# A change to a kernel

A Trainium2 kernel in raw Bass. Each change is traced through the code before it is run; then its result is given, and at the end why.

## The kernel

This version passes the check below. Parts that the changes do not touch are left out, as marked.

~~~python
from collections import defaultdict
from contextlib import ExitStack
import concourse.bass as bass
from concourse import mybir
P = 128
F32 = mybir.dt.float32
F16 = mybir.dt.float16
I32 = mybir.dt.int32
ALU = mybir.AluOpType
ACT = mybir.ActivationFunctionType
AX = mybir.AxisListType
LN_EPS = 1e-5
ATT_EPS = 1e-5
HEADS = 16
# ... lines 15 to 24 stand in the diff
    D = E // HEADS
    T = 512
    TT = T // P
    BB = L // T
    NB = B * BB
    SL = FF // P
# ... lines 31 to 125 stand in the diff
        wg_hi, wg_lo = sb("wg_hi", [P, NC * P], F16), sb("wg_lo", [P, NC * P], F16)
        wu_hi, wu_lo = sb("wu_hi", [P, NC * P], F16), sb("wu_lo", [P, NC * P], F16)
        wd_hi, wd_lo = sb("wd_hi", [P, NC * P], F16), sb("wd_lo", [P, NC * P], F16)
        x_tok = sb("x_tok", [P, NB * TT, E])
        n_raw = NC * P
# ... lines 131 to 135 left out
        part, at = {}, 0
        for name, n in names:
            part[name] = arena[:, at:at + n]
            at += n
        ka, kl, qa, ql = part["k_act"], part["k_lin"], part["q_act"], part["q_lin"]
        v_T, rden, num = part["v_T"], part["rden"], part["num"]
# ... lines 142 to 153 stand in the diff
        mean_var = sb("mean_var", [P, 4, TT, 2])
        var_eps, rstd = sb("var_eps", [P, 4, TT]), sb("rstd", [P, 4, TT])
        minus_mean, shift = sb("minus_mean", [P, 4, TT]), sb("shift", [P, 4, TT])
        minus_half = sb("minus_half", [P, TT])
        ident, head_ones, ones = sb("ident", [P, P]), sb("head_ones", [P, P]), sb("ones", [P, P])
        max_diag = sb("max_diag", [P, P])
        watt_raw = [sb(f"w{w}_raw", [P, P]) for w in "qkvo"]
        watt_t = [sb(f"w{w}_T", [P, P]) for w in "qkvo"]
        watt_hi = [sb(f"w{w}_hi", [P, P], F16) for w in "qkv"]
        watt_lo = [sb(f"w{w}_lo", [P, P], F16) for w in "qkv"]
        bo_all = sb("bo_all", [P, P])
        warm = sb("warm", [P, TT])
        amax_part = sb("amax_part", [P, 3, NP])
        scal = sb("scal", [P, 40])
        def col(i):
            return scal[:, i:i + 1]
        amax_row, amax_all, pow2, scale, unscale = ([col(6 * k + i) for i in range(6)] for k in range(5))
# ... lines 171 to 178 stand in the diff
            if name not in sems:
                sems[name] = ctx.enter_context(nc.semaphore(name))
            return sems[name]
        x_rows = x_d.rearrange("b l e -> (b l) e")
        out_rows = out_d.rearrange("b l e -> (b l) e")
        def block_rows(rows, blk):
# ... lines 185 to 187 left out
        def x_flat(blk):
            return x_block(blk).rearrange("p t e -> p (t e)")
        def cols(j, n=T):
            return slice(j * n, (j + 1) * n)
# ... lines 192 to 195 left out
        def _(sp):
# ... lines 197 to 215 left out
            for n in range(FIRST, LAST):
                for kind, i in sp_at[n]:
                    if kind == "store_k":
                        sp.wait_ge(sem("phi_k"), BB * (i + 1))
                        sp.dma_start(rep_d[i, 0, :, :], ka).then_inc(sem("store_k"), 16)
                    elif kind == "store_q":
                        sp.wait_ge(sem("phi_q"), BB * (i + 1))
                        sp.dma_start(rep_d[i, 1, :, :], qa).then_inc(sem("store_q"), 16)
                    elif kind == "k_rep":
                        b, d = divmod(i, D)
                        sp.wait_ge(sem("store_k"), 16 * (b + 1))
                        if i >= NR:
                            sp.wait_ge(sem("k_v"), BB * (i - NR + 1))
                        src = rep_d[b, 0, :, :].rearrange("(h d) t -> h d t", d=D)[:, d:d + 1, :]
                        sp.dma_start(ring("k_rep", i), src.to_broadcast([HEADS, D, L])).then_inc(sem(f"k_rep{i % NR}"), 16)
                    elif kind == "q_rep":
                        b, d = divmod(i, D)
                        sp.wait_ge(sem("store_q"), 16 * (b + 1))
                        if i >= NR:
                            sp.wait_ge(sem("q_state"), i - NR + 1)
                        src = rep_d[b, 1, :, :].rearrange("(h d) t -> h d t", d=D)[:, d:d + 1, :]
                        sp.dma_start(ring("q_rep", i), src.to_broadcast([HEADS, D, L])).then_inc(sem(f"q_rep{i % NR}"), 16)
                    elif kind == "out":
                        blk = segs[i][1]
                        sp.wait_ge(sem("resid"), i + 1)
                        sp.dma_start(block_rows(out_rows, blk), x_block(blk)).then_inc(sem("out"), 16)
# ... lines 242 to 308 stand in the diff
                if 0 <= n - LAG < NU:
                    down(n - LAG)
                if n == 0:
                    spread(DN)
                for kind, i in pe_at[n]:
                    if kind == "norm_T":
# ... lines 315 to 397 stand in the diff
                act.activation(hi[:, cols(x, FF)], raw[:, cols(x, FF)], ACT.Copy, scale=scale[k]).then_inc(sem(f"w{w}_hi"), 1)
            def silu(n):
# ... lines 400 to 422 stand in the diff
                    if kind == "wg_hi":
                        weight_high("g", wg_hi, raw_g, G, i)
                    elif kind == "wu_hi":
                        weight_high("u", wu_hi, raw_u, U, i)
# ... lines 427 to 452 stand in the diff
                        if b:
# ... lines 454 to 475 stand in the diff
                        act.activation(ka[:, :], ka[:, :], ACT.Exp).then_inc(sem("exp_k"), 1)
                        act.wait_ge(sem("q_evac"), BB * (i + 1))
                        act.activation(qa[:, :], qa[:, :], ACT.Exp).then_inc(sem("exp_q"), 1)
                    elif kind == "den_evac":
                        b, j = divmod(i, BB)
# ... lines 481 to 491 stand in the diff
                                       ).then_inc(sem("watt_hi"), 1)
        @block.vector
        def _(dve):
            def norm_stats(blk, k, out):
                for t in range(TT):
                    made = dve.bn_stats(stats[:, k, t, :], x_tok[:, blk * TT + t, :])
                made.then_inc(sem(out), 1)
            def norm_aggr(k, done, value, out):
                dve.wait_ge(sem(done), value)
                for t in range(TT):
                    made = dve.bn_aggr(mean_var[:, k, t, :], stats[:, k, t, :])
# ... lines 503 to 509 stand in the diff
                step = n_raw // NP
                dve.tensor_reduce(amax_part[:, k, i:i + 1], raw[:, cols(i, step)], AX.X, ALU.max,
                                  apply_absolute_value=True).then_inc(sem(f"w{w}_max"), 1)
            def whole_max(w, k):
                dve.wait_ge(sem(f"w{w}_max"), NP)
                dve.tensor_reduce(amax_row[k], amax_part[:, k, :], AX.X, ALU.max).then_inc(sem("w_row"), 1)
            def diagonal(k):
                dve.wait_ge(sem("w_row"), k + 1)
                if k:
# ... lines 519 to 525 stand in the diff
                dve.tensor_scalar(pow2[k].bitcast(I32), amax_all[k].bitcast(I32), EXP_MASK, None, ALU.bitwise_and
                                  ).then_inc(sem("chain"), 1)
                chain[0] += 1
                dve.wait_ge(sem("chain"), chain[0])
                dve.tensor_scalar(unscale[k], pow2[k], 2.0 ** -60, 2.0 ** -W_EXP, ALU.max, ALU.mult
# ... lines 531 to 533 left out
                dve.reciprocal(scale[k], unscale[k]).then_inc(sem(out), 1)
            def weight_scale(k):
                dve.wait_ge(sem("spread"), k + 1)
                take_scale(k, "w_scale")
            def weight_low(w, hi, lo, raw, k, x):
                dve.wait_ge(sem(f"w{w}_hi"), x + 1)
                dve.scalar_tensor_tensor(lo[:, cols(x, FF)], raw[:, cols(x, FF)], scale[k], hi[:, cols(x, FF)],
                                         ALU.mult, ALU.subtract).then_inc(sem(f"w{w}_lo"), 1)
# ... lines 542 to 551 stand in the diff
            norm_aggr(0, "stats", 1, "aggr")
            for i in range(NP):
                piece_max("g", raw_g, G, i)
            whole_max("g", G)
            xn_low(0)
            dve.wait_ge(sem("pool_const"), 1)
# ... lines 558 to 568 left out
            dve.tensor_scalar(h_scale, scale[G], 2.0 ** -H_EXP, None, ALU.mult).then_inc(sem("h_scale"), 1)
            dve.wait_ge(sem("w_scale"), 2)
# ... lines 571 to 574 left out
                piece_max("d", raw_d, DN, i)
            whole_max("d", DN)
            diagonal(DN)
            dve.wait_ge(sem("h_scale"), 1)
# ... lines 579 to 589 stand in the diff
                    dve.wait_ge(sem("w_scale"), 3)
                    dve.wait_ge(sem("gu_unscale"), 1)
                    dve.tensor_tensor(out_scale, gu_unscale, unscale[DN], ALU.mult).then_inc(sem("out_scale"), 1)
                elif n == 3:
                    weight_low("d", wd_hi, wd_lo, raw_d, DN, 0)
                for kind, i in dve_at[n]:
# ... lines 596 to 601 left out
                    elif kind == "stats":
                        f, blk = segs[i]
                        if f == 1:
                            dve.wait_ge(sem(f"x_in{blk}"), 16)
                        else:
                            dve.wait_ge(sem("att_resid"), blk + 1)
                        norm_stats(blk, i % 2, "stats")
                    elif kind == "aggr":
                        norm_aggr(i % 2, "stats", i + 1, "aggr")
                    elif kind == "xn_lo":
                        xn_low(i)
# ... lines 613 to 619 stand in the diff
                        norm_stats(i, 2 + i % 2, "att_stats")
                    elif kind == "att_aggr":
# ... lines 622 to 628 stand in the diff
                        j = i % BB
                        dve.scalar_tensor_tensor(ka[:, cols(j)], ka[:, cols(j)], 1.0, kl[:, cols(j)], ALU.min, ALU.add
                                                 ).then_inc(sem("phi_k"), 1)
                    elif kind == "phi_q":
                        dve.wait_ge(sem("exp_q"), i // BB + 1)
                        j = i % BB
                        dve.scalar_tensor_tensor(qa[:, cols(j)], qa[:, cols(j)], 1.0, ql[:, cols(j)], ALU.min, ALU.add
                                                 ).then_inc(sem("phi_q"), 1)
                    elif kind == "z_scan":
                        j = i % BB
                        dve.wait_ge(sem("phi_k"), i + 1)
                        if j:
                            dve.wait_ge(sem("z_scan"), i)
                        first = kl[:, j * T - 1:j * T] if j else 0.0
# ... lines 643 to 654 stand in the diff
                        dve.tensor_tensor(ring("kv", i) if d else num, ring("q_rep", i), ring("kv", i), ALU.mult
                                          ).then_inc(sem("q_state"), 1)
                    elif kind == "recip":
                        b, d = divmod(i, D)
                        dve.wait_ge(sem("den_evac"), BB * b + d // TT + 1)
                        dve.reciprocal(rden[:, cols(d, P)], rden[:, cols(d, P)]).then_inc(sem("recip"), 1)
                    elif kind == "att_out":
                        b, j = divmod(i, BB)
                        dve.wait_ge(sem("num_add"), added(b * D + D - 1) - BB + j + 1)
                        dve.wait_ge(sem("recip"), D * b + TT * (j + 1))
                        dve.tensor_tensor(num[:, cols(j)], num[:, cols(j)], rden[:, cols(j)], ALU.mult
                                          ).then_inc(sem("att_out"), 1)
# ... lines 667 to 673 stand in the diff
                                          ).then_inc(sem("watt_row"), 1)
                        dve.wait_ge(sem("watt_row"), i + 1)
                        if i:
                            dve.wait_ge(sem("watt_spread"), i)
                        else:
                            dve.wait_ge(sem("spread"), 3)
                        dve.tensor_scalar(max_diag[:, :], ident[:, :], amax_row[Q + i], None, ALU.mult
                                          ).then_inc(sem("watt_diag"), 1)
                    elif kind == "watt_scale":
                        dve.wait_ge(sem("watt_spread"), i + 1)
                        take_scale(Q + i, "watt_scale")
                    elif kind == "watt_lo":
# ... lines 686 to 691 stand in the diff
                pool.wait_ge(sem(done), value)
                pool.tensor_scalar(var_eps[:, k, :], mean_var[:, k, :, 1], LN_EPS, None, ALU.add).then_inc(sem("var_eps"), 1)
                steps[0] += 1
                pool.wait_ge(sem("var_eps"), steps[0])
                pool.tensor_tensor(rstd[:, k, :], var_eps[:, k, :], minus_half[:, :], ALU.pow).then_inc(sem("rstd"), 1)
                pool.tensor_scalar(minus_mean[:, k, :], mean_var[:, k, :, 0], -1.0, None, ALU.mult
                                   ).then_inc(sem("minus_mean"), 1)
                pool.wait_ge(sem("rstd"), steps[0])
                pool.wait_ge(sem("minus_mean"), steps[0])
                pool.tensor_tensor(shift[:, k, :], minus_mean[:, k, :], rstd[:, k, :], ALU.mult).then_inc(sem(out), 1)
            steps = [0]
            pool.memset(ident[:, :], 0.0).then_inc(sem("pool_zero"), 1)
            pool.memset(head_ones[:, :], 1.0).then_inc(sem("pool_one"), 1)
# ... lines 705 to 711 left out
            pool.affine_select(out=by_head, in_=by_head, compare_op=ALU.is_ge, fill=0.0,
                               base=0, pattern=[[-D, HEADS], [0, D]], channel_multiplier=1).then_inc(sem("pool_one"), 1)
            pool.wait_ge(sem("pool_one"), 2)
            pool.affine_select(out=by_head, in_=by_head, compare_op=ALU.is_ge, fill=0.0,
                               base=D - 1, pattern=[[D, HEADS], [0, D]], channel_multiplier=-1).then_inc(sem("pool_const"), 1)
            row_scale(0, "aggr", 1, "shift")
            for n in range(FIRST, LAST):
                for kind, i in pool_at[n]:
                    if kind == "rstd":
                        row_scale(i % 2, "aggr", i + 1, "shift")
                    elif kind == "att_rstd":
                        row_scale(2 + i % 2, "att_aggr", i + 1, "att_shift")
# ... lines 724 to 730 stand in the diff
                        j = i % BB
                        pool.wait_ge(sem("z_scan"), i + 1)
                        pool.wait_ge(sem("phi_q"), i + 1)
                        pool.tensor_tensor(ql[:, cols(j)], qa[:, cols(j)], kl[:, cols(j)], ALU.mult).then_inc(sem("q_z"), 1)
                    elif kind == "k_v":
                        b, d = divmod(i, D)
                        pool.wait_ge(sem(f"k_rep{i % NR}"), 16 * (i // NR + 1))
                        pool.wait_ge(sem("v_evac"), BB * (b + 1))
                        if i >= NR:
                            pool.wait_ge(sem("q_state"), i - NR + 1)
                            if (i - NR) % D:
                                pool.wait_ge(sem("num_add"), added(i - NR))
                        for j in range(BB):
                            pool.tensor_tensor(ring("kv", i)[:, cols(j)], ring("k_rep", i)[:, cols(j)], v_T[:, cols(j)],
                                               ALU.mult).then_inc(sem("k_v"), 1)
                    elif kind == "num_add":
                        pool.wait_ge(sem("q_state"), i + 1)
                        if i % D > 1:
                            pool.wait_ge(sem("num_add"), added(i - 1))
                        for j in range(BB):
                            pool.tensor_tensor(num[:, cols(j)], num[:, cols(j)], ring("kv", i)[:, cols(j)], ALU.add
                                               ).then_inc(sem("num_add"), 1)
# ... lines 753 to 770 left out
~~~

## The check

Each version is built for the chip and then run in the instruction-level simulator with its race detector on. The run must end, and the outputs must be finite and agree with the reference within bounds. A version can fail by a data race, a semaphore race, a deadlock, NaN or inf, wrong values, a read of memory that it has not written, or a refusal by the build. The simulator fills memory that was never written with NaN and refuses most reads of bytes that still belong to an earlier tile.

## Change 1, to the kernel above

~~~diff
--- before.py
+++ after.py
@@ -15,10 +15,10 @@
 W_EXP = 4
 H_EXP = 2 * (7 + W_EXP + 1) - 15
 EXP_MASK = 0x7F800000
-LAG = 6
-PACE = 8
+LAG = 4
+PACE = 12
+ATT_STEP = 104
 NORM_LEAD = 16
-ATT_LEN = 110
 def macaron_program(nc, x_d, wq_d, wk_d, wv_d, wo_d, bo_d, wg_d, wu_d, wd_d, out_d):
     B, L, E = x_d.shape
     X, _, FF = wg_d.shape
@@ -31,95 +31,114 @@
     NC = X * SL
     NP = 4
     assert E == P and BB == 2 and FF % P == 0 and L % T == 0 and X % NP == 0
-    order = [(1, 0), (1, 1), (1, 2)]
-    for b in range(3, B):
-        order += [(2, b - 3), (1, b)]
-    order += [(2, b) for b in range(B - 3, B)]
+    order = [(1, 0), (1, 1), (1, 2), (1, 3), (2, 0), (1, 4), (2, 1), (1, 5), (2, 2), (1, 6), (1, 7)]
+    order += [(2, b) for b in range(3, B)]
     segs = [(f, b * BB + j) for f, b in order for j in range(BB)]
     seg_of = {fb: s for s, fb in enumerate(segs)}
     NS = len(segs)
     NU = NS * NC
-    free_from = {b: NC * (seg_of[1, b * BB + BB - 1] + 1) + LAG + 5 for b in range(B)}
-    att_at = {B - 1: free_from[B - 1]}
-    for b in range(B - 2, -1, -1):
-        att_at[b] = max(att_at[b + 1] - ATT_LEN, free_from[b])
-    first_round = {b: att_at[b] + 32 for b in range(B)}
+    assert B == 8 and len(seg_of) == 2 * NB
     pe_at, act_at, dve_at, pool_at, sp_at = (defaultdict(list) for _ in range(5))
-    norm_at = {}
+    held = {}
+    def take(t, kind, i, units=2):
+        while any(t + k in held for k in range(units)):
+            t += 1
+        held.update({t + k: (kind, i) for k in range(units)})
+        pe_at[t].append((kind, i))
+        return t
     for s, (f, blk) in enumerate(segs):
-        at = norm_at[s] = NC * s - NORM_LEAD
-        if f == 2:
-            at = norm_at[s] = max(at, first_round[blk // BB] + PACE * D + 8)
+        at = NC * s - NORM_LEAD
         if s:
             dve_at[at].append(("stats", s))
             dve_at[at + 1].append(("aggr", s))
             pool_at[at + 1].append(("rstd", s))
-            act_at[at + 3].append(("norm", s))
-            pe_at[at + 7].append(("norm_T", s))
-            act_at[at + 8].append(("xn_hi", s))
-            dve_at[at + 9].append(("xn_lo", s))
-        end = NC * (s + 1) + LAG
-        act_at[end].append(("down_evac", s))
-        pe_at[end + 2].append(("out_T", s))
-        dve_at[end + 3].append(("resid", s))
+            for t in range(TT):
+                act_at[at + 3 + t].append(("norm", TT * s + t))
+            t = take(at + 7, "norm_T", s)
+            act_at[t + 1].append(("xn_hi", s))
+            dve_at[t + 1].append(("xn_lo", s))
+        t = take(NC * (s + 1) + LAG + 1, "out_T", s)
+        dve_at[t + 1].append(("resid", s))
         if f == 2:
-            sp_at[end + 4].append(("out", s))
+            sp_at[t + 2].append(("out", s))
+    for i, w in enumerate("qkvo"):
+        t = take(12 + 12 * i, "watt_T", i)
+        act_at[t + 1].append(("watt_copy", i))
+        if w != "o":
+            dve_at[t + 2].append(("watt_max", i))
+            t = take(t + 4, "watt_spread", i)
+            dve_at[t + 1].append(("watt_scale", i))
+            act_at[t + 3].append(("watt_hi", i))
+            dve_at[t + 4].append(("watt_lo", i))
+    first = NC * BB + LAG + 5
     for b in range(B):
-        at, t0 = att_at[b], first_round[b]
+        at = first + ATT_STEP * b
+        assert at >= NC * (seg_of[1, b * BB + BB - 1] + 1) + LAG + 4
+        t = at
         for j in range(BB):
-            a, u = b * BB + j, at + 8 * j
+            a, u = b * BB + j, at + 2 * j
             dve_at[u].append(("att_stats", a))
             dve_at[u + 1].append(("att_aggr", a))
             pool_at[u + 1].append(("att_rstd", a))
-            act_at[u + 3].append(("att_norm", a))
-            pool_at[u + 6].append(("x_bias", a))
-            pe_at[u + 7].append(("att_T", a))
-            act_at[u + 8].append(("xa_hi", a))
-            dve_at[u + 9].append(("xa_lo", a))
-            pe_at[u + 11].append(("proj_k", a))
-            act_at[u + 12].append(("k_evac", a))
-            pe_at[u + 13].append(("proj_q", a))
-            act_at[u + 14].append(("q_evac", a))
-            pe_at[at + 23 + 2 * j].append(("proj_v", a))
-            act_at[at + 24 + 2 * j].append(("v_evac", a))
-            dve_at[at + 25 + j].append(("phi_k", a))
-            dve_at[at + 27 + j].append(("phi_q", a))
-            dve_at[t0 - 1 + j].append(("z_scan", a))
-            pool_at[t0 + j].append(("q_z", a))
-            pe_at[t0 + 4 + 2 * j].append(("den", a))
-            act_at[t0 + 5 + 2 * j].append(("den_evac", a))
-            dve_at[t0 + PACE * D + 1 + 2 * j].append(("att_out", a))
-            pe_at[t0 + PACE * D + 5 + 2 * j].append(("wo", a))
-            dve_at[t0 + PACE * D + 6 + 2 * j].append(("att_resid", a))
-        act_at[at + 23].append(("exp", b))
-        sp_at[at + 27].append(("store_k", b))
-        sp_at[at + 29].append(("store_q", b))
+            for i in range(TT):
+                act_at[u + 3 + i].append(("att_norm", TT * a + i))
+            pool_at[u + 8].append(("x_bias", a))
+            t = take(max(t, u + 7), "att_T", a)
+            act_at[t + 1].append(("xa_hi", a))
+            dve_at[t + 1].append(("xa_lo", a))
+            t += 2
+        for j in range(BB):
+            a = b * BB + j
+            t = take(t, "proj_k", a)
+            act_at[t + 1].append(("k_evac", a))
+            t = take(t + 2, "proj_q", a)
+            act_at[t + 1].append(("q_evac", a))
+            t += 2
+        for j in range(BB):
+            t = take(t, "proj_v", b * BB + j)
+            act_at[t + 1].append(("v_evac", b * BB + j))
+            t += 2
+        act_at[t].append(("exp", b))
+        for j in range(BB):
+            a = b * BB + j
+            dve_at[t + 2 + j].append(("phi_k", a))
+            dve_at[t + 4 + j].append(("phi_q", a))
+            dve_at[t + 6 + 2 * j].append(("z_scan", a))
+            pool_at[t + 7 + 2 * j].append(("q_z", a))
+            u = take(t + 10 + 2 * j, "den", a)
+            act_at[u + 1].append(("den_evac", a))
+        sp_at[t + 4].append(("store_k", b))
+        sp_at[t + 6].append(("store_q", b))
+        t0 = t + 11
         for d in range(D):
             r, t = b * D + d, t0 + PACE * d
-            lead = t0 - 2 + PACE * max(d - 1, 0)
-            sp_at[lead].append(("k_rep", r))
-            sp_at[lead].append(("q_rep", r))
+            sp_at[max(t - PACE, t0 - 4)].append(("k_rep", r))
+            sp_at[max(t - PACE, t0 - 4)].append(("q_rep", r))
             pool_at[t].append(("k_v", r))
-            dve_at[t + 3].append(("kv_scan", r))
-            dve_at[t + 5].append(("q_state", r))
+            dve_at[t + 2].append(("kv_scan", BB * r))
+            dve_at[t + 4].append(("kv_scan", BB * r + 1))
+            dve_at[t + 6].append(("q_state", r))
             if d:
-                pool_at[t + 6].append(("num_add", r))
-            dve_at[t + 7].append(("recip", r))
+                pool_at[t + 7].append(("num_add", r))
+            dve_at[t + 8].append(("recip", r))
+        t = t0 + PACE * D - 2
+        for j in range(BB):
+            a = b * BB + j
+            dve_at[t + j].append(("att_out", a))
+            u = take(t + 1 + j, "wo", a)
+            dve_at[u + 1].append(("att_resid", a))
+        assert u + 1 <= NC * seg_of[2, b * BB] - NORM_LEAD
     for x in range(1, X):
-        for w, lead in (("g", -1), ("u", 0), ("d", 6)):
+        for w, lead in (("g", -1), ("u", 0), ("d", 5)):
             act_at[SL * (x - 1) + lead].append(("w" + w + "_hi", x))
             dve_at[SL * (x - 1) + lead + 1].append(("w" + w + "_lo", x))
-    for i, w in enumerate("qkvo"):
-        u = 12 + 18 * i
-        pe_at[u].append(("watt_T", i))
-        act_at[u + 1].append(("watt_copy", i))
-        if w != "o":
-            dve_at[u + 4].append(("watt_max", i))
-            pe_at[u + 9].append(("watt_spread", i))
-            dve_at[u + 10].append(("watt_scale", i))
-            act_at[u + 13].append(("watt_hi", i))
-            dve_at[u + 15].append(("watt_lo", i))
     FIRST, LAST = -1, NU + LAG + 8
+    consumer = {"norm_T": "xn_lo", "out_T": "resid", "att_T": "xa_lo", "proj_k": "k_evac", "proj_q": "q_evac",
+                "proj_v": "v_evac", "den": "den_evac", "wo": "att_resid", "watt_T": "watt_copy",
+                "watt_spread": "watt_scale", "spread": "w_scale"}
+    turns = [("norm_T", 0), ("spread", 0), ("spread", 1), ("spread", 2)]
+    turns += [held[t] for t in sorted(held) if held.get(t - 1) != held[t]]
+    turn = {use: i for i, use in enumerate(turns)}
     with ExitStack() as ctx:
         def sb(name, shape, dt=F32):
             return ctx.enter_context(nc.sbuf_tensor(name, shape, dt))
@@ -142,12 +161,11 @@
         def ring(name, i):
             return part[name][:, i % NR * L:(i % NR + 1) * L]
         silu_sb = sb("silu_sb", [P, 3, T])
-        h_sb = sb("h_sb", [P, 2, 2, T])
-        NH = 4
-        h_hi, h_lo = sb("h_hi", [P, NH, 2, T], F16), sb("h_lo", [P, NH, 2, T], F16)
+        NH = 8
+        h_hi, h_lo = sb("h_hi", [P, NH, T], F16), sb("h_lo", [P, NH, T], F16)
         NX = 3
         xn_hi, xn_lo = sb("xn_hi", [P, NX, T], F16), sb("xn_lo", [P, NX, T], F16)
-        down_sb = sb("down_sb", [P, 2, T])
+        down_sb = sb("down_sb", [P, T])
         xn_tok = sb("xn_tok", [P, 4, T])
         xa_hi, xa_lo = sb("xa_hi", [P, BB, T], F16), sb("xa_lo", [P, BB, T], F16)
         stats = sb("stats", [P, 4, TT, 6])
@@ -171,8 +189,8 @@
         h_scale, gu_unscale, out_scale = col(30), col(31), col(32)
         G, U, DN, Q, K, V = range(6)
         psum = [ctx.enter_context(nc.psum_tensor(f"bank{i}", [P, T], F32)) for i in range(8)]
-        gate_ps, up_ps, down_ps = psum[0:2], psum[2:4], psum[4:6]
-        ffn_ps, att_ps = psum[6], psum[7]
+        NG, NUP = 3, 3
+        gate_ps, up_ps, down_ps, misc_ps = psum[0:3], psum[3:6], psum[6], psum[7]
         rep_d = nc.dram_tensor("rep_scratch", (B, 2, P, L), F32, kind="Internal").ap()
         sems = {}
         def sem(name):
@@ -242,67 +260,67 @@
             sp.wait_ge(sem("out"), 16 * NB)
         @block.tensor
         def _(pe):
+            def take_turn(kind, i):
+                before = turn[kind, i] - 1
+                if before >= 0:
+                    was, k = turns[before]
+                    pe.wait_ge(sem(consumer[was]), k + 1)
             def spread(i):
-                pe.wait_ge(sem("pool_const"), 1)
                 pe.wait_ge(sem("w_diag"), i + 1)
-                if i:
-                    pe.wait_ge(sem("w_scale"), i)
-                pe.matmul(att_ps[:, 0:P], ones[:, :], max_diag[:, :], start=True, stop=True).then_inc(sem("spread"), 1)
+                take_turn("spread", i)
+                pe.matmul(misc_ps[:, 0:P], ones[:, :], max_diag[:, :], start=True, stop=True).then_inc(sem("spread"), 1)
             def norm_T(s):
-                pe.wait_ge(sem("norm"), s + 1)
-                if s >= 2:
-                    pe.wait_ge(sem("resid"), s - 1)
-                elif s:
-                    pe.wait_ge(sem("xn_lo"), s)
+                pe.wait_ge(sem("norm"), TT * (s + 1))
+                take_turn("norm_T", s)
                 for t in range(TT):
-                    made = pe.transpose(ffn_ps[:, cols(t, P)], xn_tok[:, s % 2, cols(t, P)], ident[:, :])
+                    made = pe.transpose(misc_ps[:, cols(t, P)], xn_tok[:, s % 2, cols(t, P)], ident[:, :])
                 made.then_inc(sem("norm_T"), 1)
             def gate(n):
                 s, c = divmod(n, NC)
-                i, bank = s % NX, gate_ps[n % 2]
+                i, bank = s % NX, gate_ps[n % NG]
                 if c == 0:
                     pe.wait_ge(sem("xn_lo"), s + 1)
                 if s == 0 and c % SL == 0:
                     pe.wait_ge(sem("wg_lo"), c // SL + 1)
-                if n >= 2:
-                    pe.wait_ge(sem("silu"), n - 1)
+                if n >= NG:
+                    pe.wait_ge(sem("silu"), n - NG + 1)
                 pe.matmul(bank[:, :], wg_hi[:, cols(c, P)], xn_hi[:, i, :], start=True, stop=False)
                 pe.matmul(bank[:, :], wg_hi[:, cols(c, P)], xn_lo[:, i, :], start=False, stop=False)
                 pe.matmul(bank[:, :], wg_lo[:, cols(c, P)], xn_hi[:, i, :], start=False, stop=True).then_inc(sem("gate"), 1)
             def up(n):
                 s, c = divmod(n, NC)
-                i, bank = s % NX, up_ps[n % 2]
+                i, bank = s % NX, up_ps[n % NUP]
                 if s == 0 and c % SL == 0:
                     pe.wait_ge(sem("wu_lo"), c // SL + 1)
-                if n >= 2:
-                    pe.wait_ge(sem("h"), n - 1)
+                if n >= NUP:
+                    pe.wait_ge(sem("h_lo"), n - NUP + 1)
                 pe.matmul(bank[:, :], wu_hi[:, cols(c, P)], xn_hi[:, i, :], start=True, stop=False)
                 pe.matmul(bank[:, :], wu_hi[:, cols(c, P)], xn_lo[:, i, :], start=False, stop=False)
                 pe.matmul(bank[:, :], wu_lo[:, cols(c, P)], xn_hi[:, i, :], start=False, stop=True).then_inc(sem("up"), 1)
             def down(n):
                 s, c = divmod(n, NC)
-                i, half, bank = n // 2 % NH, n % 2, down_ps[s % 2]
-                pe.wait_ge(sem("h_lo"), n // 2 + 1)
+                i = n % NH
+                pe.wait_ge(sem("h_lo"), n + 1)
                 if s == 0 and c % SL == 0:
                     pe.wait_ge(sem("wd_lo"), c // SL + 1)
-                if c == 0 and s >= 2:
-                    pe.wait_ge(sem("down_evac"), s - 1)
-                pe.matmul(bank[:, :], wd_lo[:, cols(c, P)], h_hi[:, i, half, :], start=c == 0, stop=False)
-                pe.matmul(bank[:, :], wd_hi[:, cols(c, P)], h_hi[:, i, half, :], start=False, stop=False)
-                pe.matmul(bank[:, :], wd_hi[:, cols(c, P)], h_lo[:, i, half, :], start=False, stop=c == NC - 1
+                if c == 0 and s:
+                    pe.wait_ge(sem("down_evac"), s)
+                pe.matmul(down_ps[:, :], wd_lo[:, cols(c, P)], h_hi[:, i, :], start=c == 0, stop=False)
+                pe.matmul(down_ps[:, :], wd_hi[:, cols(c, P)], h_hi[:, i, :], start=False, stop=False)
+                pe.matmul(down_ps[:, :], wd_hi[:, cols(c, P)], h_lo[:, i, :], start=False, stop=c == NC - 1
                           ).then_inc(sem("down"), 1)
             def project(w, j):
-                pe.matmul(att_ps[:, :], watt_hi[w][:, :], xa_hi[:, j, :], start=True, stop=False)
-                pe.matmul(att_ps[:, :], watt_hi[w][:, :], xa_lo[:, j, :], start=False, stop=False)
-                return pe.matmul(att_ps[:, :], watt_lo[w][:, :], xa_hi[:, j, :], start=False, stop=True)
+                pe.matmul(misc_ps[:, :], watt_hi[w][:, :], xa_hi[:, j, :], start=True, stop=False)
+                pe.matmul(misc_ps[:, :], watt_hi[w][:, :], xa_lo[:, j, :], start=False, stop=False)
+                return pe.matmul(misc_ps[:, :], watt_lo[w][:, :], xa_hi[:, j, :], start=False, stop=True)
             pe.wait_ge(sem("pool_const"), 1)
             norm_T(0)
             spread(G)
-            gate(0)
-            gate(1)
+            for n in range(NG):
+                gate(n)
             spread(U)
             for n in range(FIRST, LAST):
-                if 2 <= n < NU:
+                if NG <= n < NU:
                     gate(n)
                 if 0 <= n < NU:
                     up(n)
@@ -315,83 +333,61 @@
                         norm_T(i)
                     elif kind == "out_T":
                         pe.wait_ge(sem("down_evac"), i + 1)
-                        pe.wait_ge(sem("xn_lo"), min(i + 2, NS))
-                        if i == NS - 1:
-                            pe.wait_ge(sem("resid"), i)
+                        take_turn(kind, i)
                         for t in range(TT):
-                            made = pe.transpose(ffn_ps[:, cols(t, P)], down_sb[:, i % 2, cols(t, P)], ident[:, :])
+                            made = pe.transpose(misc_ps[:, cols(t, P)], down_sb[:, cols(t, P)], ident[:, :])
                         made.then_inc(sem("out_T"), 1)
                     elif kind == "att_T":
-                        pe.wait_ge(sem("att_norm"), i + 1)
-                        if i == 0:
-                            pe.wait_ge(sem("watt_copy"), 4)
-                        elif i % BB == 0:
-                            pe.wait_ge(sem("att_resid"), i)
-                        else:
-                            pe.wait_ge(sem("q_evac"), i)
+                        pe.wait_ge(sem("att_norm"), TT * (i + 1))
+                        take_turn(kind, i)
                         for t in range(TT):
-                            made = pe.transpose(att_ps[:, cols(t, P)], xn_tok[:, 2 + i % 2, cols(t, P)], ident[:, :])
+                            made = pe.transpose(misc_ps[:, cols(t, P)], xn_tok[:, 2 + i % 2, cols(t, P)], ident[:, :])
                         made.then_inc(sem("att_T"), 1)
                     elif kind == "proj_k":
                         pe.wait_ge(sem("xa_lo"), i + 1)
                         pe.wait_ge(sem("watt_lo"), 2)
+                        take_turn(kind, i)
                         project(1, i % BB).then_inc(sem("proj_k"), 1)
                     elif kind == "proj_q":
-                        pe.wait_ge(sem("xa_lo"), i + 1)
                         pe.wait_ge(sem("watt_lo"), 1)
-                        pe.wait_ge(sem("k_evac"), i + 1)
+                        take_turn(kind, i)
                         project(0, i % BB).then_inc(sem("proj_q"), 1)
                     elif kind == "proj_v":
-                        pe.wait_ge(sem("xa_lo"), i + 1)
                         pe.wait_ge(sem("watt_lo"), 3)
-                        if i % BB:
-                            pe.wait_ge(sem("v_evac"), i)
-                        else:
-                            pe.wait_ge(sem("q_evac"), i + BB)
+                        take_turn(kind, i)
                         project(2, i % BB).then_inc(sem("proj_v"), 1)
                     elif kind == "den":
                         pe.wait_ge(sem("q_z"), i + 1)
-                        if i % BB:
-                            pe.wait_ge(sem("den_evac"), i)
-                        else:
-                            pe.wait_ge(sem("v_evac"), i + BB)
-                        pe.matmul(att_ps[:, :], head_ones[:, :], ql[:, cols(i % BB)], start=True, stop=True
+                        take_turn(kind, i)
+                        pe.matmul(misc_ps[:, :], head_ones[:, :], ql[:, cols(i % BB)], start=True, stop=True
                                   ).then_inc(sem("den"), 1)
                     elif kind == "wo":
                         pe.wait_ge(sem("att_out"), i + 1)
                         pe.wait_ge(sem("watt_copy"), 4)
-                        if i % BB:
-                            pe.wait_ge(sem("att_resid"), i)
-                        else:
-                            pe.wait_ge(sem("den_evac"), i + BB)
+                        take_turn(kind, i)
                         for t in range(TT):
-                            made = pe.matmul(att_ps[:, cols(t, P)], num[:, cols(i % BB * TT + t, P)], watt_t[3][:, :],
+                            made = pe.matmul(misc_ps[:, cols(t, P)], num[:, cols(i % BB * TT + t, P)], watt_t[3][:, :],
                                              start=True, stop=True)
                         made.then_inc(sem("wo"), 1)
                     elif kind == "watt_T":
                         pe.wait_ge(sem(f"watt_in{i}"), 16)
-                        if i:
-                            pe.wait_ge(sem("watt_scale"), i)
-                        else:
-                            pe.wait_ge(sem("w_scale"), 3)
-                        pe.transpose(att_ps[:, 0:P], watt_raw[i][:, :], ident[:, :]).then_inc(sem("watt_T"), 1)
+                        take_turn(kind, i)
+                        pe.transpose(misc_ps[:, 0:P], watt_raw[i][:, :], ident[:, :]).then_inc(sem("watt_T"), 1)
                     elif kind == "watt_spread":
                         pe.wait_ge(sem("watt_diag"), i + 1)
-                        pe.wait_ge(sem("watt_copy"), i + 1)
-                        pe.matmul(att_ps[:, 0:P], ones[:, :], max_diag[:, :], start=True, stop=True
+                        take_turn(kind, i)
+                        pe.matmul(misc_ps[:, 0:P], ones[:, :], max_diag[:, :], start=True, stop=True
                                   ).then_inc(sem("watt_spread"), 1)
         @block.scalar
         def _(act):
-            def norm(blk, k, out):
-                for t in range(TT):
-                    made = act.activation(xn_tok[:, k, cols(t, P)], x_tok[:, blk * TT + t, :], ACT.Identity,
-                                          bias=shift[:, k, t:t + 1], scale=rstd[:, k, t:t + 1])
-                made.then_inc(sem(out), 1)
+            def norm(blk, t, k, out):
+                act.activation(xn_tok[:, k, cols(t, P)], x_tok[:, blk * TT + t, :], ACT.Identity,
+                               bias=shift[:, k, t:t + 1], scale=rstd[:, k, t:t + 1]).then_inc(sem(out), 1)
             def xn_high(s):
                 act.wait_ge(sem("norm_T"), s + 1)
                 if s >= NX:
                     act.wait_ge(sem("up"), NC * (s - NX + 1))
-                act.activation(xn_hi[:, s % NX, :], ffn_ps[:, :], ACT.Copy).then_inc(sem("xn_hi"), 1)
+                act.activation(xn_hi[:, s % NX, :], misc_ps[:, :], ACT.Copy).then_inc(sem("xn_hi"), 1)
             def weight_high(w, hi, raw, k, x):
                 if x == 0:
                     act.wait_ge(sem("w_scale"), k + 1)
@@ -400,23 +396,34 @@
                 act.wait_ge(sem("gate"), n + 1)
                 if n >= 3:
                     act.wait_ge(sem("h"), n - 2)
-                act.activation(silu_sb[:, n % 3, :], gate_ps[n % 2][:, :], ACT.Silu, scale=unscale[G]).then_inc(sem("silu"), 1)
+                act.activation(silu_sb[:, n % 3, :], gate_ps[n % NG][:, :], ACT.Silu, scale=unscale[G]).then_inc(sem("silu"), 1)
+            def high(n):
+                act.wait_ge(sem("h"), n + 1)
+                if n >= NH:
+                    act.wait_ge(sem("down"), n - NH + 1)
+                act.activation(h_hi[:, n % NH, :], up_ps[n % NUP][:, :], ACT.Copy).then_inc(sem("h_hi"), 1)
+            def down_evac(s):
+                act.wait_ge(sem("down"), NC * (s + 1))
+                if s:
+                    act.wait_ge(sem("out_T"), s)
+                else:
+                    act.wait_ge(sem("out_scale"), 1)
+                act.activation(down_sb[:, :], down_ps[:, :], ACT.Copy, scale=out_scale).then_inc(sem("down_evac"), 1)
             act.wait_ge(sem("pool_half"), 1)
             act.activation(warm[:, :], minus_half[:, :], ACT.Silu)
             act.wait_ge(sem("shift"), 1)
-            norm(0, 0, "norm")
+            for t in range(TT):
+                norm(0, t, 0, "norm")
             xn_high(0)
             weight_high("g", wg_hi, raw_g, G, 0)
             weight_high("u", wu_hi, raw_u, U, 0)
             for n in range(FIRST, LAST):
+                if n >= NC + LAG and (n - LAG) % NC == 0:
+                    down_evac((n - LAG) // NC - 1)
+                if 0 <= n - 1 < NU:
+                    high(n - 1)
                 if 0 <= n < NU:
                     silu(n)
-                if n >= 2 and n % 2 == 0 and n <= NU:
-                    p = n // 2 - 1
-                    act.wait_ge(sem("h"), 2 * p + 2)
-                    if p >= NH:
-                        act.wait_ge(sem("down"), 2 * (p - NH) + 2)
-                    act.activation(h_hi[:, p % NH, :, :], h_sb[:, p % 2, :, :], ACT.Copy).then_inc(sem("h_hi"), 1)
                 if n == 2:
                     weight_high("d", wd_hi, raw_d, DN, 0)
                 for kind, i in act_at[n]:
@@ -427,26 +434,20 @@
                     elif kind == "wd_hi":
                         weight_high("d", wd_hi, raw_d, DN, i)
                     elif kind == "norm":
-                        act.wait_ge(sem("shift"), i + 1)
-                        norm(segs[i][1], i % 2, "norm")
+                        k, t = divmod(i, TT)
+                        act.wait_ge(sem("shift"), k + 1)
+                        norm(segs[k][1], t, k % 2, "norm")
                     elif kind == "xn_hi":
                         xn_high(i)
-                    elif kind == "down_evac":
-                        act.wait_ge(sem("down"), NC * (i + 1))
-                        if i == 0:
-                            act.wait_ge(sem("out_scale"), 1)
-                        if i >= 2:
-                            act.wait_ge(sem("out_T"), i - 1)
-                        act.activation(down_sb[:, i % 2, :], down_ps[i % 2][:, :], ACT.Copy, scale=out_scale
-                                       ).then_inc(sem("down_evac"), 1)
                     elif kind == "att_norm":
-                        act.wait_ge(sem("att_shift"), i + 1)
-                        norm(i, 2 + i % 2, "att_norm")
+                        a, t = divmod(i, TT)
+                        act.wait_ge(sem("att_shift"), a + 1)
+                        norm(a, t, 2 + a % 2, "att_norm")
                     elif kind == "xa_hi":
                         act.wait_ge(sem("att_T"), i + 1)
                         if i >= BB:
                             act.wait_ge(sem("proj_v"), i - BB + 1)
-                        act.activation(xa_hi[:, i % BB, :], att_ps[:, :], ACT.Copy).then_inc(sem("xa_hi"), 1)
+                        act.activation(xa_hi[:, i % BB, :], misc_ps[:, :], ACT.Copy).then_inc(sem("xa_hi"), 1)
                     elif kind == "k_evac":
                         b, j = divmod(i, BB)
                         act.wait_ge(sem("proj_k"), i + 1)
@@ -454,22 +455,22 @@
                             act.wait_ge(sem("store_k"), 16 * b)
                             act.wait_ge(sem("z_scan"), BB * b)
                             act.wait_ge(sem("q_z"), BB * b)
-                        act.activation(ka[:, cols(j)], att_ps[:, :], ACT.Copy, scale=unscale[K])
-                        act.activation(kl[:, cols(j)], att_ps[:, :], ACT.Relu, scale=unscale[K]).then_inc(sem("k_evac"), 1)
+                        act.activation(ka[:, cols(j)], misc_ps[:, :], ACT.Copy, scale=unscale[K])
+                        act.activation(kl[:, cols(j)], misc_ps[:, :], ACT.Relu, scale=unscale[K]).then_inc(sem("k_evac"), 1)
                     elif kind == "q_evac":
                         b, j = divmod(i, BB)
                         act.wait_ge(sem("proj_q"), i + 1)
                         if b:
                             act.wait_ge(sem("store_q"), 16 * b)
                             act.wait_ge(sem("den"), BB * b)
-                        act.activation(qa[:, cols(j)], att_ps[:, :], ACT.Copy, scale=unscale[Q])
-                        act.activation(ql[:, cols(j)], att_ps[:, :], ACT.Relu, scale=unscale[Q]).then_inc(sem("q_evac"), 1)
+                        act.activation(qa[:, cols(j)], misc_ps[:, :], ACT.Copy, scale=unscale[Q])
+                        act.activation(ql[:, cols(j)], misc_ps[:, :], ACT.Relu, scale=unscale[Q]).then_inc(sem("q_evac"), 1)
                     elif kind == "v_evac":
                         b, j = divmod(i, BB)
                         act.wait_ge(sem("proj_v"), i + 1)
                         if b:
                             act.wait_ge(sem("k_v"), BB * D * b)
-                        act.activation(v_T[:, cols(j)], att_ps[:, :], ACT.Copy, scale=unscale[V]
+                        act.activation(v_T[:, cols(j)], misc_ps[:, :], ACT.Copy, scale=unscale[V]
                                        ).then_inc(sem("v_evac"), 1)
                     elif kind == "exp":
                         act.wait_ge(sem("k_evac"), BB * (i + 1))
@@ -481,11 +482,11 @@
                         act.wait_ge(sem("den"), i + 1)
                         if b:
                             act.wait_ge(sem("att_out"), BB * b)
-                        act.activation(rden[:, cols(j)], att_ps[:, :], ACT.Copy, bias=ATT_EPS
+                        act.activation(rden[:, cols(j)], misc_ps[:, :], ACT.Copy, bias=ATT_EPS
                                        ).then_inc(sem("den_evac"), 1)
                     elif kind == "watt_copy":
                         act.wait_ge(sem("watt_T"), i + 1)
-                        act.activation(watt_t[i][:, :], att_ps[:, 0:P], ACT.Copy).then_inc(sem("watt_copy"), 1)
+                        act.activation(watt_t[i][:, :], misc_ps[:, 0:P], ACT.Copy).then_inc(sem("watt_copy"), 1)
                     elif kind == "watt_hi":
                         act.wait_ge(sem("watt_scale"), i + 1)
                         act.activation(watt_hi[i][:, :], watt_t[i][:, :], ACT.Copy, scale=scale[Q + i]
@@ -503,7 +504,7 @@
                 made.then_inc(sem(out), 1)
             def xn_low(s):
                 dve.wait_ge(sem("xn_hi"), s + 1)
-                dve.tensor_tensor(xn_lo[:, s % NX, :], ffn_ps[:, :], xn_hi[:, s % NX, :], ALU.subtract
+                dve.tensor_tensor(xn_lo[:, s % NX, :], misc_ps[:, :], xn_hi[:, s % NX, :], ALU.subtract
                                   ).then_inc(sem("xn_lo"), 1)
             def piece_max(w, raw, k, i):
                 dve.wait_ge(sem(f"w{w}_in{i}"), 16)
@@ -519,7 +520,7 @@
                     dve.wait_ge(sem("spread"), k)
                 dve.tensor_scalar(max_diag[:, :], ident[:, :], amax_row[k], None, ALU.mult).then_inc(sem("w_diag"), 1)
             def take_scale(k, out):
-                made = dve.tensor_reduce(amax_all[k], att_ps[:, 0:P], AX.X, ALU.max)
+                made = dve.tensor_reduce(amax_all[k], misc_ps[:, 0:P], AX.X, ALU.max)
                 made.then_inc(sem("chain"), 1)
                 chain[0] += 1
                 dve.wait_ge(sem("chain"), chain[0])
@@ -542,10 +543,12 @@
             def h(n):
                 dve.wait_ge(sem("silu"), n + 1)
                 dve.wait_ge(sem("up"), n + 1)
-                if n % 2 == 0 and n >= 4:
-                    dve.wait_ge(sem("h_lo"), n // 2 - 1)
-                dve.scalar_tensor_tensor(h_sb[:, n // 2 % 2, n % 2, :], silu_sb[:, n % 3, :], h_scale, up_ps[n % 2][:, :],
+                dve.scalar_tensor_tensor(up_ps[n % NUP][:, :], silu_sb[:, n % 3, :], h_scale, up_ps[n % NUP][:, :],
                                          ALU.mult, ALU.mult).then_inc(sem("h"), 1)
+            def low(n):
+                dve.wait_ge(sem("h_hi"), n + 1)
+                dve.tensor_tensor(h_lo[:, n % NH, :], up_ps[n % NUP][:, :], h_hi[:, n % NH, :], ALU.subtract
+                                  ).then_inc(sem("h_lo"), 1)
             chain = [0]
             dve.wait_ge(sem("x_in0"), 16)
             norm_stats(0, 0, "stats")
@@ -579,11 +582,6 @@
             for n in range(FIRST, LAST):
                 if 0 <= n < NU:
                     h(n)
-                if n >= 2 and n % 2 == 0 and n <= NU:
-                    p = n // 2 - 1
-                    dve.wait_ge(sem("h_hi"), p + 1)
-                    dve.tensor_tensor(h_lo[:, p % NH, :, :], h_sb[:, p % 2, :, :], h_hi[:, p % NH, :, :], ALU.subtract
-                                      ).then_inc(sem("h_lo"), 1)
                 if n == 1:
                     weight_scale(DN)
                 elif n == 2:
@@ -613,7 +611,7 @@
                     elif kind == "resid":
                         blk = segs[i][1]
                         dve.wait_ge(sem("out_T"), i + 1)
-                        dve.tensor_tensor(x_flat(blk), ffn_ps[:, :], x_flat(blk), ALU.add
+                        dve.tensor_tensor(x_flat(blk), misc_ps[:, :], x_flat(blk), ALU.add
                                           ).then_inc(sem("resid"), 1)
                     elif kind == "att_stats":
                         dve.wait_ge(sem("resid"), seg_of[1, i] + 1)
@@ -622,7 +620,7 @@
                         norm_aggr(2 + i % 2, "att_stats", i + 1, "att_aggr")
                     elif kind == "xa_lo":
                         dve.wait_ge(sem("xa_hi"), i + 1)
-                        dve.tensor_tensor(xa_lo[:, i % BB, :], att_ps[:, :], xa_hi[:, i % BB, :], ALU.subtract
+                        dve.tensor_tensor(xa_lo[:, i % BB, :], misc_ps[:, :], xa_hi[:, i % BB, :], ALU.subtract
                                           ).then_inc(sem("xa_lo"), 1)
                     elif kind == "phi_k":
                         dve.wait_ge(sem("exp_k"), i // BB + 1)
@@ -643,12 +641,17 @@
                         dve.tensor_tensor_scan(kl[:, cols(j)], ka[:, cols(j)], ka[:, cols(j)], first, ALU.add, ALU.bypass
                                                ).then_inc(sem("z_scan"), 1)
                     elif kind == "kv_scan":
-                        buf = ring("kv", i)
-                        dve.wait_ge(sem("k_v"), BB * (i + 1))
-                        dve.tensor_tensor_scan(buf, buf, buf, 0.0, ALU.add, ALU.bypass).then_inc(sem("kv_scan"), 1)
+                        r, j = divmod(i, BB)
+                        buf = ring("kv", r)
+                        dve.wait_ge(sem("k_v"), i + 1)
+                        if j:
+                            dve.wait_ge(sem("kv_scan"), i)
+                        first = buf[:, j * T - 1:j * T] if j else 0.0
+                        dve.tensor_tensor_scan(buf[:, cols(j)], buf[:, cols(j)], buf[:, cols(j)], first, ALU.add, ALU.bypass
+                                               ).then_inc(sem("kv_scan"), 1)
                     elif kind == "q_state":
                         b, d = divmod(i, D)
-                        dve.wait_ge(sem("kv_scan"), i + 1)
+                        dve.wait_ge(sem("kv_scan"), BB * (i + 1))
                         dve.wait_ge(sem(f"q_rep{i % NR}"), 16 * (i // NR + 1))
                         if d == 0 and b:
                             dve.wait_ge(sem("wo"), BB * b)
@@ -667,7 +670,7 @@
                     elif kind == "att_resid":
                         dve.wait_ge(sem("wo"), i + 1)
                         dve.wait_ge(sem("x_bias"), i + 1)
-                        dve.tensor_tensor(x_flat(i), att_ps[:, :], x_flat(i), ALU.add).then_inc(sem("att_resid"), 1)
+                        dve.tensor_tensor(x_flat(i), misc_ps[:, :], x_flat(i), ALU.add).then_inc(sem("att_resid"), 1)
                     elif kind == "watt_max":
                         dve.wait_ge(sem("watt_copy"), i + 1)
                         dve.tensor_reduce(amax_row[Q + i], watt_t[i][:, :], AX.X, ALU.max, apply_absolute_value=True
@@ -686,6 +689,8 @@
                         dve.wait_ge(sem("watt_hi"), i + 1)
                         dve.scalar_tensor_tensor(watt_lo[i][:, :], watt_t[i][:, :], scale[Q + i], watt_hi[i][:, :],
                                                  ALU.mult, ALU.subtract).then_inc(sem("watt_lo"), 1)
+                if 0 <= n < NU:
+                    low(n)
         @block.gpsimd
         def _(pool):
             def row_scale(k, done, value, out):
@@ -724,7 +729,7 @@
                     elif kind == "x_bias":
                         if i == 0:
                             pool.wait_ge(sem("bo_in"), 16)
-                        pool.wait_ge(sem("att_norm"), i + 1)
+                        pool.wait_ge(sem("att_norm"), TT * (i + 1))
                         bias = bo_all[:, :].rearrange("p (a e) -> p a e", a=1).to_broadcast([P, TT, E])
                         pool.tensor_tensor(x_block(i), x_block(i), bias, ALU.add).then_inc(sem("x_bias"), 1)
                     elif kind == "q_z":
~~~

### Trace

1. The hunks in order.
- Constants: `LAG` 4, `PACE` 12, `ATT_STEP` 104.
- Schedule: fixed `order`, `take` reserving two units of one PSUM bank, `turns`/`consumer` tables.
- Buffers: `h_sb` removed, `h_hi`/`h_lo` become 8 slots of T, `down_sb` one slot.
- PSUM: gate banks 0-2, up banks 3-5, down bank 6, misc bank 7.
- PE: `take_turn`, three gates in the prologue, waits moved to the 3-deep banks.
- ACT: norm per t, `high`, `down_evac` at step start, `misc_ps` reads.
- DVE: `h` in place in PSUM, `low` at step end, `kv_scan` in halves.
- Pool: `x_bias` waits `TT * (i + 1)`.

2. Sizes. D = 128/16 = 8. B = 8 is asserted, and L = BB*T = 1024. The new asserts bound NC. For b = 7, `2*NC + 9 + 728 >= 22*NC + 8` gives NC <= 36. For b = 0, an end near 2NC+9+133 must be at most 8*NC-16, so NC is at least about 27. NC is a multiple of X, itself a multiple of 4; 32 is the natural value, used below. The shapes themselves are not printed.

3. Do the asserts hold for NC = 32? `first` = 73. The required starts are 72, 136, 200, 264, 392, 520, 648, 712, and the actual ones are 73, 177, 281, 385, 489, 593, 697, 801. All hold. The tightest end is b = 7. norm_T sits at 32s-9 and out_T at 32(s+1)+5. att_T is at 808 and 810; projections run at 812, 814, 816, 818; proj_v is at 820, then 822 collides with 823 and moves to 825, so exp is at 827 and t0 = 838. wo starts at 932+1 = 933, held by out_T (933, 934), so 935; the second is at 937. 938 <= 32*30-16 = 944 holds.

4. Misc bank. Is each tenant ordered after the last reader of the previous one? `take_turn` waits `sem(consumer[was]), k + 1`. The readers of norm_T are `xn_hi` then `xn_lo`, and `xn_lo` waits on `xn_hi`. For proj_k, ACT reads twice and the second instruction increments; the ScalarE queue is strict FIFO per the Trainium skill's TensorE page. out_T ends in resid, wo in att_resid, den in den_evac. Each consumer semaphore rises in index order. The table is sorted by held unit, which equals PE emission order. norm_T 0 and the spreads come before unit 12, where watt_T 0 stands. For spread(DN) at n == 0 the wait is w_scale 2. Every reader is covered.

5. Watt units: T at 12, 25 (24 held by norm_T 1), 39 (37-38 held by out_T 0), 48; spreads at 16, 29, 43. `watt_max` at t+2 precedes the spread at t+4, and the scale at t+1 precedes hi at t+3. `max_diag` reuse waits `watt_spread` i. No order is inverted.

6. Gate and up rings. gate(3) waits silu 1, the reader of bank 0. up(3) waits h_lo 1, after h(0), high(0), low(0), because low waits h_hi and high waits h. `h` reads SBUF `silu_sb` and one PSUM tensor and writes fp32 PSUM, which the PSUM page permits. `low` has one PSUM input too. The writer and both readers of an up bank are serialized by h, h_hi, h_lo.

7. h slots. high(8) waits down 1, so slot 0 was consumed; `h_lo` slot 0 inherits this through h_hi 9. silu(3) waits h 1 for `silu_sb` slot 0. down(0) at PE step 4 waits h_lo 1 and wd_lo 1, produced in DVE step 3.

8. Can the step lockstep deadlock? DVE low(n) ends step n and waits ACT high(n) at the start of ACT step n+1, so ACT step n must finish. PE up(n) waits low(n-3). ACT step-n items wait on PE steps at most n: xn_hi, k_evac and den_evac are placed at t+1. A DVE item at t+1 needs PE t and ACT t+1. Start: ACT n == 2 needs w_scale 3 from DVE step 1, which needs spread(DN) in PE step 0, which needs the prologue diagonal and w_scale 2. low(0) needs only ACT step 1's first instruction. This resolves.

9. Prologue gate(2) comes before spread(U). `if s == 0 and c % SL == 0` would make it wait wg_lo 2 if SL were 2, and wg_lo for x = 1 lies in the DVE loop behind `weight_scale` of U, a cycle. With NC = 32 that needs X = 16 and FF = 256. For X = 8 or 4, SL is 4 or 8 and only c = 0 waits. FF is not printed; SL >= 4 is the likelier reading, but this stays open.

10. Weight slices for SL = 4: wd x = 1 has hi at 5 and lo at 6; down(4) is at PE step 8. wg_lo x = 1 is at step 0 against gate(4). In time.

11. Down bank. down(31) issues at step 35, down_evac(0) at ACT step 36, before high(35). down(32) at PE step 36 waits down_evac 1; ACT reaches it after step 35 only. down_evac(1) waits out_T 1, issued at 37. The last is n = 1028, out_T 1029, out 1031, below LAST 1036.

12. kv_scan halves. k_v increments per half, so `i + 1` equals BB*r+j+1. The j = 1 scan reads `buf[:, j * T - 1:j * T]` and waits kv_scan i, closing the same-engine read-after-write. q_state waits BB*(i+1).

13. Batch overlap: batch b+1 begins 104 later while b finishes near 135. v_evac at relative 124 waits k_v 16b, whose last Pool slot is 121. num is rewritten at 147 after wo; rden waits att_out; ka waits store_k, z_scan and q_z; ql waits den. xa slots wait proj_v. Dropped xa_lo waits in proj_q and proj_v are implied by the earlier proj_k waits on PE. SP requests at t-12 (t0-4 for d = 0) wait for the batch's own stores and for older ring slots, so no cycle arises.

14. Norm pieces: `norm_T` waits 4(s+1), att_T 4(i+1) and x_bias 4(i+1), matching four increments. `xn_tok` reuse follows ACT's earlier wait on norm_T s-1. PE's pool_const wait survives before `norm_T(0)`. SBUF shrinks.

15. Weighing: no fault follows from printed lines. The riskiest new access is `h` writing the up bank in place, closed by up's wait on h_lo n-NUP+1. The remaining danger is gate(2) under SL = 2, a deadlock if the shapes were so. The forecast is a pass.

Verdict before the run: it passes the check (chance of passing: 83 in 100).

### Result

The version failed with a data race.

~~~text
RaceCondition: Single-core race (core 0)
WRITE(xn_tok) without proper synchronization with prior op READ(xn_tok) which is PE instruction #751, but this WRITE is only synchronized with PE instructions through #732.
Prior Instruction I-1574 :  PE Matmult out=[dt.float32@bank7_set+384:[[512, 128], [1, 128]]] in=[dt.float32@ident_set:[[128, 128], [1, 128]], dt.float32@xn_tok_set+1408:[[2048, 128], [1, 128]]] start_tensor_calc=True stop_tensor_calc=True is_transpose=True tile_size=(128, 128) tile_position=(0, 0)  update:S[att_T]++1
Current Instruction I-14378 : ACT Activation wait:S[att_shift]>=1 out=[dt.float32@xn_tok_set+1408:[[2048, 128], [1, 128]]] in=[dt.float32@x_tok_set+384:[[8192, 128], [1, 128]], dt.float32@shift_set+11:[[16, 128], [1, 1]], dt.float32@rstd_set+11:[[16, 128], [1, 1]], 0] func=ActivationFunctionType.Identity  update:S[att_norm]++1
~~~

## Trying a fix

The ACT write with `att_shift`>=1, x_tok offset 384 and xn_tok offset 1408 is block 0's piece t = 3 in slot 2. The prior PE read is the last transpose of `att_T` 0, so it may run before its input is written. With `u = at + 2 * j`, `att_norm` pieces lie at u+3 to u+6: block 0 at at+3 to at+6, block 1 at at+5 to at+8. The increments are (0,0), (0,1), (0,2), (1,0), then (0,3). Count 4 therefore arrives before block 0's fourth piece, contrary to step 14. `act_at[u + 3 + i].append(("att_norm", TT * a + i))` with that two-step pitch sets it off; `x_bias` has the same wrong count. The repair can count each block alone: a semaphore per `a % BB` keeps the schedule.

~~~diff
--- before.py
+++ after.py
@@ -339,5 +339,5 @@
                         made.then_inc(sem("out_T"), 1)
                     elif kind == "att_T":
-                        pe.wait_ge(sem("att_norm"), TT * (i + 1))
+                        pe.wait_ge(sem(f"att_norm{i % BB}"), TT * (i // BB + 1))
                         take_turn(kind, i)
                         for t in range(TT):
@@ -443,5 +443,5 @@
                         a, t = divmod(i, TT)
                         act.wait_ge(sem("att_shift"), a + 1)
-                        norm(a, t, 2 + a % 2, "att_norm")
+                        norm(a, t, 2 + a % 2, f"att_norm{a % BB}")
                     elif kind == "xa_hi":
                         act.wait_ge(sem("att_T"), i + 1)
@@ -730,5 +730,5 @@
                         if i == 0:
                             pool.wait_ge(sem("bo_in"), 16)
-                        pool.wait_ge(sem("att_norm"), TT * (i + 1))
+                        pool.wait_ge(sem(f"att_norm{i % BB}"), TT * (i // BB + 1))
                         bias = bo_all[:, :].rearrange("p (a e) -> p a e", a=1).to_broadcast([P, TT, E])
                         pool.tensor_tensor(x_block(i), x_block(i), bias, ALU.add).then_inc(sem("x_bias"), 1)
~~~

Each semaphore now counts only the blocks of one parity, whose pieces never interleave, so 4 * (i // 2 + 1) means all four pieces of block i. Both `att_T` and `x_bias` wait for block 0's last piece, at ACT step at+6, ahead of their steps at+7 and at+8, so no cycle arises. One semaphore is added. The ffn norms stay 32 steps apart and need no change. The remaining risk is a second fault hidden in the dense new schedule or in left-out lines. Chance of passing: 84 in 100.

The patched version passed the check.

The pass confirms that counting each parity's pieces apart orders `att_T` and `x_bias` after all four pieces of their own block; the patched version was not run on a chip. This cures the fault and keeps the two-step pitch, the overlap and the split norm, at the price of one more semaphore. The edit to `x_bias` was not tested alone.

## Why change 1 failed

The rule is the code's own counting: a wait on a shared semaphore names a number of increments, not which pieces made them. Before the change `norm` incremented once, on the block's last piece, and the blocks stood 8 units apart, so `i + 1` meant that block i was complete.

No other wait made up for it. With NC = 32, the value that the trace takes since the shapes are not printed, `first` is 73 and att_T 0 sits in PE step 80. The gate and up matmuls there need nothing later than high(77), in ACT step 78, while the last piece of block 0 is in ACT step 79.

A chip would be harmed whenever PE runs ahead this way, because it transposes columns not yet written; this was not run on a chip.

The trace in hindsight. Step 14 failed: "`norm_T` waits 4(s+1), att_T 4(i+1) and x_bias 4(i+1), matching four increments." It counted the increments per block and assumed they arrive block by block. Listing `act_at` for the first batch, with `u` = 73 and 75, would have shown the order. Step 8 had even noted that `up(n)` waits only for low(n-3), so PE can stand ahead of the ACT step that holds the last piece.

Step 15's "no fault follows from printed lines" falls with it, as does naming the in-place `h` write the riskiest access. `norm` is safe from this, since the pieces of neighbouring segments do not overlap.

Step 9 left a possible deadlock open if SL were 2. The patched version has the same prologue gates and is not stuck, so that suspicion did not apply to the tested shapes.

To carry over. When one increment per block is split into several on a shared semaphore, and the pieces of neighbouring blocks are scheduled at overlapping steps, list the increments in queue order and check which piece supplies the awaited count.
